# A change to a kernel

A Trainium2 kernel in Tile for eight cores. Each change is traced through the code before it is run; then its result is given, and at the end why.

## The inputs

From the reference program:

~~~python
kernel_name = 'mk_hybrid_d1_jaxref_r8_4687b9'
~~~

The reference program's inputs, by name, type and shape, before any split over the cores:

~~~text
L0_attn_a_inputs: bfloat16 [2, 1024, 512]
L0_attn_a_conv_w: bfloat16 [3, 512, 384]
L0_attn_a_conv_b: bfloat16 [384]
L0_attn_a_wq: bfloat16 [128, 16, 64]
L0_attn_a_bq: bfloat16 [16, 64]
L0_attn_a_wk: bfloat16 [128, 16, 64]
L0_attn_a_bk: bfloat16 [16, 64]
L0_attn_a_wv: bfloat16 [128, 16, 64]
L0_attn_a_bv: bfloat16 [16, 64]
L0_attn_a_wo: bfloat16 [16, 64, 128]
L0_attn_a_bo: bfloat16 [128]
L0_attn_a_proj_w: bfloat16 [128, 512]
L0_attn_a_proj_b: bfloat16 [512]
L0_attn_b_weight_qkv: bfloat16 [6144, 512]
L0_attn_b_weight_proj: bfloat16 [512, 4096]
L0_ffn_gate_w: bfloat16 [16, 512]
L0_ffn_u: bfloat16 [896, 512]
L0_ffn_g: bfloat16 [896, 512]
L0_ffn_d: bfloat16 [512, 896]
~~~

## The kernel

This version passes the check below. Parts that the changes do not touch are left out, as marked.

~~~python
import heapq
import ml_dtypes
import numpy as np
import concourse.bass as bass
import concourse.tile as tile
from concourse import mybir
from concourse.libnrt import PhysicalAddress, get_dma_mask_from_physical, logical_to_physical_core_id
from concourse.masks import make_identity
BF = mybir.dt.bfloat16
H = mybir.dt.float16
F32 = mybir.dt.float32
U32 = mybir.dt.uint32
ALU = mybir.AluOpType
AF = mybir.ActivationFunctionType
AX = mybir.AxisListType
ET = mybir.EngineType
GROUPS = [list(range(8))]
EPS = 1e-5
NEG = -1e9
def input_shard_spec():
    return {}
DVE, ACT, POOL = "DVE", "ACT", "POOL"
# ... lines 23 to 32 left out
    def __init__(self):
        self.t = None
        self.waiting = []
class Schedule:
    def __init__(self):
        self.t, self.live, self.seq = 0.0, 0, 0
        self.free = {DVE: 0.0, ACT: 0.0, POOL: 0.0}
        self.todo = {DVE: [], ACT: [], POOL: []}
        self.booked = {DVE: (0.0, 0), ACT: (0.0, 0), POOL: (0.0, 0)}
        self.heap = []
        self.fill = None
    def push(self, at, fn):
        self.seq += 1
        heapq.heappush(self.heap, (at, self.seq, fn))
    def chain(self, delay, ops, ev=None, free=0, gap=190.0, urgent=0, after=None):
        ops = list(ops)
        def run(i, at):
            eng, ns, fn = ops[i][:3]
            fn()
            done = at + (ops[i][3] if len(ops[i]) > 3 else ns)
            end = at + ns
            if urgent > 1 and i + 1 < len(ops):
                self.booked[ops[i + 1][0]] = done + 130.0, -urgent
            self.free[eng] = end
            self.push(end + 0.01, lambda: self.dispatch(eng, end))
            if i + 1 < len(ops):
                self.push(done + 130.0, lambda: ready(i + 1, done + 130.0))
                return
            if ev is not None:
                ev.t = done + 180.0
                for go in ev.waiting:
                    go()
            if free:
                self.push(done, lambda: self.release(free))
        def ready(i, at):
            eng = ops[i][0]
            self.seq += 1
            heapq.heappush(self.todo[eng], (-urgent, self.seq, ops[i][1], lambda t: run(i, t)))
            if self.free[eng] <= at:
                self.dispatch(eng, at)
        def begin():
            at = t0 if after is None else max(t0, after.t - 50.0)
            self.push(at, lambda: ready(0, at))
        t0 = self.t + delay + gap
        if after is None or after.t is not None:
            begin()
        else:
            after.waiting.append(begin)
    def dispatch(self, eng, at):
        if self.todo[eng] and self.free[eng] <= at:
            prio, _, ns, fn = self.todo[eng][0]
            book, level = self.booked[eng]
            if prio > level and at < book < at + ns - 200.0:
                self.push(book + 0.01, lambda: self.dispatch(eng, book + 0.01))
                return
            heapq.heappop(self.todo[eng])
            fn(at)
    def release(self, k):
        self.live -= k
    def advance(self):
        while self.heap and self.heap[0][0] <= self.t:
            heapq.heappop(self.heap)[2]()
    def run(self, streams):
        st = [dict(g=g, ready=self.t, wait=None) for g in streams]
        while st or self.heap:
            self.advance()
            if not st and not self.heap:
                break
            for s in st:
                if s["wait"] is not None and s["wait"].t is not None:
                    s["ready"] = max(s["ready"], s["wait"].t)
                    s["wait"] = None
            live = [s for s in st if s["wait"] is None]
            now = [s for s in live if s["ready"] <= self.t]
            if not now or self.live > 6:
                times = [s["ready"] for s in live if s["ready"] > self.t] + [h[0] for h in self.heap[:1]]
                assert times, f"streams wait for each other: {self.t} {self.live} {[s['g'].__name__ for s in st]}"
                t = max(self.t, min(times))
                if self.fill is not None and st and self.live <= 6 and t - self.t > 150.0:
                    self.fill(min(512, int((t - self.t) * 1.6)))
                self.t = t
                continue
            s = now[0]
            try:
                y = next(s["g"])
            except StopIteration:
                st.remove(s)
                continue
            if isinstance(y, Event):
                s["wait"] = y
            elif isinstance(y, tuple):
                s["ready"] = max(self.t, y[1])
            else:
                self.t += y
                s["ready"] = self.t
def cols(n):
    return n / 1.95
def kernel(tc, ins, outs):
    nc = tc.nc
# ... lines 132 to 145 left out
    ):
        class Region:
            def __init__(self, at=0):
                self.at = at
            def tile(self, shape, dt, name):
                t = sh.tile(shape, dt, name=name, offset=self.at)
                n = int(np.prod(shape[1:])) * mybir.dt.size(dt)
                self.at += (n + 31) // 32 * 32
                return t
        aa, ab = Region(), Region()
        S = Schedule()
        chain = S.chain
        def bank(dt=F32, n=512):
            S.live += 1
            return pp.tile([128, n], dt, name="bank", tag="bank")
        cw = aa.tile([128, 12, 384], BF, name="cw")
        cwv = ins["L0_attn_a_conv_w"][:, :, :].rearrange("k (c p) f -> p (k c) f", p=128)
        def load_cw(eng, k):
            eng.dma_start(out=cw[:, 4 * k : 4 * k + 4, :], in_=cwv[:, 4 * k : 4 * k + 4, :])
        xb = wp_.tile([128, 2, 512], BF, name="xb")
        xh = wp_.tile([4, 512], BF, name="xh")
        msk = wp_.tile([4, 1], F32, name="msk")
        cf = wp_.tile([128, 768], BF, name="cf")
        bst = wp_.tile([11, 128], BF, name="bst")
        bsv = wp_.tile([9, 128], BF, name="bsv")
        def load_x(n):
            nc.sync.dma_start(out=xb[:, n, :], in_=x_in[n, bass.ds(pid * 128, 128), :])
# ... lines 173 to 175 left out
        def load_heads(eng, dst, nm):
            eng.dma_start(out=dst, in_=ins["L0_attn_a_" + nm][:, :].rearrange("(c a) e -> c (a e)", a=2))
# ... lines 178 to 197 left out
        for nm in ("wq", "wk", "wv"):
# ... lines 199 to 201 left out
            t = aa.tile([128, 1024], BF, name=nm)
# ... lines 203 to 206 left out
        wo = aa.tile([128, 8, 128], BF, name="wo")
# ... lines 208 to 210 left out
        pw = wp_.tile([128, 512], BF, name="pw")
        nc.sync.dma_start(out=pw[:], in_=ins["L0_attn_a_proj_w"][:, :])
        pb = wp_.tile([1, 512], BF, name="pb")
        nc.sync.dma_start(out=pb[:], in_=ins["L0_attn_a_proj_b"][:].unsqueeze(0))
        gate = wp_.tile([128, 4, 16], BF, name="gate")
        nc.sync.dma_start_transpose(gate[:], ins["L0_ffn_gate_w"][:, :])
        gw = wp_.tile([128, 4, 896], BF, name="gw")
        uw = wp_.tile([128, 4, 896], BF, name="uw")
        dw = wp_.tile([128, 7, 512], BF, name="dw")
# ... lines 220 to 223 left out
        for g in range(8):
            t = wp_.tile([128, 4, 768], BF, name=f"qkvT{g}")
            nc.sync.dma_start_transpose(t[:], ins["L0_attn_b_weight_qkv"][g * 768 : (g + 1) * 768, :])
            qkvT.append(t)
        for g in range(8):
            t = wp_.tile([128, 4, 512], BF, name=f"wpT{g}")
            nc.sync.dma_start_transpose(t[:], ins["L0_attn_b_weight_proj"][:, g * 512 : (g + 1) * 512])
            wpT.append(t)
        mhalf = wp_.tile([128, 4], F32, name="mhalf")
        nc.vector.memset(mhalf[:], -0.5)
        ones = wp_.tile([128, 512], BF, name="ones")
        nc.vector.memset(ones[:], 1.0)
        ident = wp_.tile([128, 128], BF, name="ident")
        make_identity(nc, ident[:])
        idh = wp_.tile([128, 128], H, name="idh")
        nc.gpsimd.tensor_copy(idh[:], ident[:])
        mpad = [aa.tile([128, 128], H, name=f"mpad{i}") for i in range(4)]
        for i in range(4):
            nc.gpsimd.memset(mpad[i][:], 0.0)
        vaug = aa.tile([128, 2, 16, 65], H, name="vaug")
        nc.gpsimd.memset(vaug[:, :, :, 64:65], 1.0)
        warm = wp_.tile([128, 1], F32, name="warm")
        nc.scalar.activation(warm[:], mhalf[:, 0:1], AF.Exp)
        xnT = aa.tile([128, 4, 2, 130], H, name="xnT")
        xhn = aa.tile([4, 512], H, name="xhn")
        kT = [aa.tile([128, 8, 128], H, name=f"kT{n}") for n in range(2)]
        qT = [aa.tile([128, 8, 128], H, name=f"qT{n}") for n in range(2)]
        xc = [aa.tile([128, 3, 128], H, name=f"xc{n}") for n in range(2)]
        osb = [aa.tile([128, 1024], H, name=f"osb{n}") for n in range(2)]
        oT = [aa.tile([128, 8, 128], H, name=f"oT{n}") for n in range(2)]
        over = Region()
        pT = [(over if i < 2 else aa).tile([128, 8, 128], H, name=f"pT{i}") for i in range(4)]
        mT = [aa.tile([128, 128], H, name=f"mT{i}") for i in range(4)]
        wpad = [ap_.tile([128, 128], H, name=f"wpad{n}") for n in range(2)]
        exq = wp_.tile([128, 896], BF, name="exq")
        x1 = [ap_.tile([128, 512], F32, name=f"x1_{n}") for n in range(2)]
        x2 = [ap_.tile([128, 512], F32, name=f"x2_{n}") for n in range(2)]
        x3 = [ap_.tile([128, 512], F32, name=f"x3_{n}") for n in range(2)]
        mine = [ap_.tile([128, 512], BF, name=f"mine{n}") for n in range(2)]
        bT = wp_.tile([128, 11], F32, name="bT")
        bTb = wp_.tile([128, 9], H, name="bTb")
        b8 = wp_.tile([128, 11], F32, name="b8")
        bo2 = wp_.tile([128, 1], F32, name="bo2")
        yT = ab.tile([128, 4, 2, 128], H, name="yT")
        xd = ab.tile([128, 4, 128], H, name="xd")
        v0 = ab.tile([128, 8, 128], H, name="v0")
        v1 = ab.tile([128, 8, 128], H, name="v1")
        kd = ab.tile([128, 8, 128], H, name="kd")
        vs = ab.tile([128, 8, 128], H, name="vs")
        vd = ab.tile([128, 8, 128], H, name="vd")
        wps = ab.tile([128, 8, 512], H, name="wps")
        tv = ab.tile([128, 32, 128], H, name="tv")
        every = [ab.tile([128, 8, 512], BF, name=f"every{n}") for n in range(2)]
        qs = [ab.tile([128, 4, 128], H, name=f"qs{i}") for i in range(8)]
        def events(k):
            return [Event() for _ in range(k)]
        def ln_ops(n, xt, xn, mask=None, P=128, src=None):
            st = rp.tile([128, 6], F32, name="st")
            mv = rp.tile([128, 2], F32, name="mv")
            ve = rp.tile([128, 1], F32, name="ve")
            rs = rp.tile([128, 1], F32, name="rs")
            def var():
                if mask is None:
                    nc.vector.tensor_scalar_add(ve[:P], mv[:P, 1:2], EPS)
                else:
                    nc.vector.tensor_scalar(ve[:P], mv[:P, 1:2], EPS, mask, ALU.add, ALU.add)
            def scale():
                nc.vector.tensor_scalar(xn, xt if src is None else src, mv[:P, 0:1], rs[:P], ALU.subtract,
                                        ALU.mult)
            return [
                (DVE, 602, lambda: nc.vector.bn_stats(st[:P], xt)),
                (DVE, 75, lambda: nc.vector.bn_aggr(mv[:P], st[:P])),
                (DVE, 70, var),
                (POOL, 505, lambda: nc.gpsimd.tensor_tensor(rs[:P], ve[:P], mhalf[:P, 0:1], op=ALU.pow)),
                (DVE, 456, scale),
            ]
        def res_ln_ops(n, add, x, xn):
            return [(DVE, 602, lambda: add(slice(0, 512)))] + ln_ops(n, x[:], xn[:])
        def xn_tile(n):
            return rp.tile([128, 512], H, name=f"xn{n}")
        def s_T(xn, dst, ev_in, ev_out):
            yield ev_in
            pt = bank(H, 1024)
            for h in range(4):
                nc.tensor.transpose(pt[:, h * 128 : (h + 1) * 128], xn[:, h * 128 : (h + 1) * 128], idh[:])
            chain(cols(512), [(ACT, 478, lambda: nc.scalar.copy(dst, pt[:, 0:512].rearrange("p (c t) -> p c t", c=4)))],
                  ev_out, 1, urgent=1)
            yield cols(512)
        order = tc.manual_schedule(engines={ET.PE, ET.DVE, ET.Activation, ET.Pool})
        order.__enter__()
        pwarm = bank()
        for i in range(10):
            nc.tensor.matmul(pwarm[:], ones[:, 0:128], ones[:], start=True, stop=True)
        S.live = 0
        S.t = 3400.0
        def keep_clock(n):
            p = pp.tile([128, 512], F32, name="bank", tag="bank")
            nc.tensor.matmul(p[:, 0:n], ones[:, 0:128], ones[:, 0:n], start=True, stop=True)
        S.fill = keep_clock
        ev_n0, ev_T0, ev_c = events(2), events(2), [events(3) for _ in range(2)]
        ev_nh, ev_h, ev_b = Event(), Event(), Event()
        xn0 = [xn_tile(n) for n in range(2)]
        chain(0.0, ln_ops(1, xb[:, 1, :], xn0[1][:]), ev_n0[1], gap=500.0, urgent=5)
        chain(0.0, ln_ops(0, xb[:, 0, :], xn0[0][:]), ev_n0[0], gap=2300.0)
        chain(0.0, ln_ops(2, xh[:], xhn[:], msk[:], 4), ev_nh, gap=1780.0, urgent=3)
        def gconst():
            for n in range(2):
                nc.gpsimd.memset(wpad[n][:], 0.0)
            nc.gpsimd.memset(exq[:], 1.0)
            nc.gpsimd.affine_select(exq[:], exq[:], pattern=[[1, 896]], base=0, channel_multiplier=-56,
                                    compare_op=ALU.is_ge, fill=0.0)
            nc.gpsimd.affine_select(exq[:], exq[:], pattern=[[-1, 896]], base=55, channel_multiplier=56,
                                    compare_op=ALU.is_ge, fill=0.0)
        ev_x = Event()
        chain(0.0, [(POOL, 2800, gconst)], gap=5000.0)
        def s_halo():
            yield ev_nh
            pth = bank(H, 1024)
            for h in range(4):
                nc.tensor.transpose(pth[:, h * 4 : h * 4 + 4], xhn[:, h * 128 : (h + 1) * 128], idh[0:4, 0:4])
            pthv = pth[:, 0:16].rearrange("p (c s n) -> p c s n", c=4, s=2)
            def put():
                nc.vector.tensor_copy(xnT[:, :, :, 0], pthv[:, :, 0, :])
                nc.vector.tensor_copy(xnT[:, :, :, 129], pthv[:, :, 1, :])
            chain(200.0, [(DVE, 150, put)], ev_h, 1, urgent=2)
            yield 200.0
        def s_bias():
            yield "at", 7300.0
            pbt = bank(BF, 1024)
            nc.tensor.transpose(pbt[:, 0:11], bst[:, :], ident[0:11, 0:11])
            def put():
                nc.vector.tensor_copy(bT[:], pbt[:, 0:11])
                nc.vector.tensor_scalar_mul(b8[:, 0:1], bT[:, 0:1], 0.125)
                nc.vector.tensor_scalar_mul(b8[:, 3:11], bT[:, 3:11], 0.125)
            chain(100.0, [(DVE, 300, put)], ev_b, 1, urgent=0)
            yield 100.0
        def s_bo():
            yield "at", 11500.0
            pbt = bank(BF, 1024)
            nc.tensor.transpose(pbt[:, 0:9], bsv[:, :], ident[0:9, 0:9])
            ev = Event()
            chain(100.0, [(DVE, 75, lambda: nc.vector.tensor_copy(bTb[:], pbt[:, 0:9]))], ev, 1)
            yield 100.0
            yield ev
            pbo = bank()
            for c in range(8):
                nc.tensor.matmul(pbo[:, 0:1], wo[:, c, :], bTb[:, c : c + 1], start=(c == 0), stop=(c == 7))
            chain(250.0, [(DVE, 70, lambda: nc.vector.tensor_add(bo2[:], pbo[:, 0:1], bTb[:, 8:9]))], None, 1)
            yield 250.0
        def s_conv(n):
            yield ev_T0[n]
            if n == 0:
                yield ev_h
                yield ev_b
            pcs = [bank() for _ in range(3)]
            for k in (1, 0, 2):
                if k == 0:
                    yield ev_h
                    yield ev_b
                if k == 2:
                    yield "at", 6700.0
                for c in range(3):
                    for h in range(4):
                        nc.tensor.matmul(pcs[c][:, 0:128], cw[:, 4 * k + h, c * 128 : (c + 1) * 128],
                                         xnT[:, h, n, k : k + 128], start=(k == 1 and h == 0), stop=(k == 2 and h == 3))
                    if k == 2:
                        sc_, bias = (0.125, b8[:, 0:1]) if c == 0 else (1.0, bT[:, c : c + 1])
                        chain(cols(512), [(ACT, 250, lambda c=c, sc_=sc_, bias=bias: nc.scalar.activation(
                            xc[n][:, c, :], pcs[c][:, 0:128], AF.Identity, bias=bias, scale=sc_))], ev_c[n][c], 1,
                              urgent=max(0, n + 1))
                    yield cols(512)
        ev_q, ev_k = [events(2) for _ in range(2)], [events(2) for _ in range(2)]
        ev_v = [events(2) for _ in range(2)]
        def s_qkv(n):
            def v(hh):
                pv = bank()
                nc.tensor.matmul(pv[:], xc[n][:, 2, :], wv[:, hh * 512 : (hh + 1) * 512], start=True, stop=True)
                chain(cols(512), [(ACT, 478, lambda: nc.scalar.copy(
                    vaug[:, n, hh * 8 : hh * 8 + 8, 0:64], pv[:].rearrange("p (h e) -> p h e", e=64)))],
                    ev_v[n][hh], 1)
            for hf in range(2):
                cs = slice(4 * hf, 4 * hf + 4)
                yield ev_c[n][0]
                if n == 1 and hf == 0:
                    yield "at", 7600.0
                pq = bank()
                for j in range(4):
                    c = 4 * hf + j
                    nc.tensor.matmul(pq[:, j * 128 : (j + 1) * 128], wq[:, c * 128 : (c + 1) * 128], xc[n][:, 0, :],
                                     start=True, stop=True)
                chain(cols(512), [(DVE, 600, lambda pq=pq, cs=cs: nc.vector.tensor_tensor(
                    qT[n][:, cs, :], pq[:].rearrange("p (a t) -> p a t", a=4),
                    b8[:, 3 + cs.start : 3 + cs.stop].unsqueeze(2).to_broadcast([128, 4, 128]), op=ALU.add))],
                    ev_q[n][hf], 1, urgent=max(0, n - 1))
                yield cols(512)
                yield ev_c[n][1]
                if n == 1 and hf == 0:
                    yield "at", 8400.0
                pk = bank()
                for j in range(4):
                    c = 4 * hf + j
                    nc.tensor.matmul(pk[:, j * 128 : (j + 1) * 128], wk[:, c * 128 : (c + 1) * 128], xc[n][:, 1, :],
                                     start=True, stop=True)
                chain(cols(512), [(ACT, 478, lambda pk=pk, cs=cs: nc.scalar.copy(
                    kT[n][:, cs, :], pk[:].rearrange("p (a t) -> p a t", a=4)))], ev_k[n][hf], 1,
                      urgent=n)
                yield cols(512)
            for hh in range(2):
                yield ev_c[n][2]
                yield "at", 9800.0
                v(hh)
                yield cols(512)
        ev_m, ev_e = [events(2) for _ in range(2)], [events(2) for _ in range(2)]
        ev_p, ev_o = [[events(2) for _ in range(2)] for _ in range(2)], [events(2) for _ in range(2)]
        ev_s = [events(2) for _ in range(2)]
        LO, HI = slice(0, 64), slice(64, 128)
        def s_score(n):
            for hf in range(2):
                i = 2 * n + hf
                yield ev_q[n][hf]
                yield ev_k[n][hf]
                sb = [bank(), bank()]
                mask(sb, 0)
                for j in range(4):
                    for s, r in zip(sb, (LO, HI)):
                        nc.tensor.matmul(s[:, j * 128 : (j + 1) * 128], qT[n][r, 4 * hf + j, :],
                                         kT[n][r, 4 * hf + j, :], start=False, stop=(j == 3))
                def mx(z, s=sb, i=i):
                    nc.vector.tensor_reduce(out=mpad[i][:, 64 * z : 64 * z + 4],
                                            in_=s[z][:].rearrange("p (a b) -> p a b", a=4),
                                            axis=AX.X, op=ALU.max, negate=True)
                pe = cols(1024) + 216.0
                chain(pe, [(DVE, 600, lambda mx=mx: (mx(0), S.release(1)), 470), (DVE, 600, lambda mx=mx: mx(1))],
                      ev_m[n][hf], 1, urgent=max(0, n - 2))
                yield pe
        def s_max(n):
            for hf in range(2):
                i = 2 * n + hf
                yield ev_m[n][hf]
                pm = bank(H, 1024)
                nc.tensor.transpose(pm[:, 0:128], mpad[i][:], idh[:])
                chain(cols(128), [(DVE, 131, lambda i=i, pm=pm: nc.vector.tensor_copy(mT[i][:], pm[:, 0:128]))],
                      ev_e[n][hf], 1, urgent=1)
                yield cols(128)
        def s_exp(n):
            for hf in range(2):
                i = 2 * n + hf
                yield ev_e[n][hf]
                sb = [bank(), bank()]
                mask(sb, 1)
                for j in range(4):
                    for s, r, o in zip(sb, (LO, HI), (0, 64)):
                        nc.tensor.matmul(s[:, j * 128 : (j + 1) * 128],
                                         ident[r, o + j : o + j + 1].to_broadcast([64, 128]), mT[i][r, :],
                                         start=False, stop=False)
                for j in range(4):
                    for s, r in zip(sb, (LO, HI)):
                        nc.tensor.matmul(s[:, j * 128 : (j + 1) * 128], kT[n][r, 4 * hf + j, :],
                                         qT[n][r, 4 * hf + j, :], start=False, stop=(j == 3))
                pe = cols(1536) + 216.0
                for z, s in enumerate(sb):
                    chain(pe, [(ACT, 478, lambda i=i, z=z, s=s: nc.scalar.activation(
                        pT[i][:, 4 * z : 4 * z + 4, :], s[:].rearrange("p (a b) -> p a b", a=4), AF.Exp))],
                        ev_p[n][hf][z], 1, urgent=1)
                if i == 1:
                    chain(pe, [(ACT, 1380, lambda: nc.scalar.activation(warm[:], mhalf[:, 0:1], AF.Silu))],
                          urgent=3, gap=1200.0)
                yield pe
        def s_pv(n):
            for hf in range(2):
                i = 2 * n + hf
                ob = osb[n][:].rearrange("p (b a z e) -> p b a z e", b=2, a=4, z=2)
                for z in range(2):
                    yield ev_p[n][hf][z]
                    yield ev_v[n][hf]
                    o = bank()
                    for j in range(4):
                        nc.tensor.matmul(o[:, j * 65 : j * 65 + 65], pT[i][:, 4 * z + j, :],
                                         vaug[:, n, 8 * hf + 2 * j + z, :], start=True, stop=True)
                    ov = o[:, 0:260].rearrange("p (a e) -> p a e", e=65)
                    rc = rp.tile([128, 4, 1], F32, name="rc")
                    chain(cols(260), [
                        (DVE, 90, lambda rc=rc, ov=ov: nc.vector.reciprocal(rc[:], ov[:, :, 64:65])),
                        (DVE, 335, lambda rc=rc, ov=ov, d=ob[:, hf, :, z, :]: nc.vector.tensor_tensor(
                            d, ov[:, :, 0:64], rc[:].to_broadcast([128, 4, 64]), op=ALU.mult)),
                    ], ev_o[n][hf] if z else None, 1, urgent=3)
                    yield cols(260)
        ev_x1 = events(2)
        xn1 = [xn_tile(n) for n in range(2)]
        def s_out(n):
            ev_oT, ev_o2 = events(2), Event()
            for hf in range(2):
                yield ev_o[n][hf]
                pt = bank(H, 1024)
                for c in range(4):
                    cc = 4 * hf + c
                    nc.tensor.transpose(pt[:, c * 128 : (c + 1) * 128], osb[n][:, cc * 128 : (cc + 1) * 128], idh[:])
                chain(cols(512), [(ACT, 478, lambda hf=hf, pt=pt: nc.scalar.copy(
                    oT[n][:, 4 * hf : 4 * hf + 4, :], pt[:, 0:512].rearrange("p (c t) -> p c t", c=4)))],
                    ev_oT[hf], 1, urgent=2)
                yield cols(512)
            po = None
            for hf in range(2):
                yield ev_oT[hf]
                po = po or bank()
                for c in range(4 * hf, 4 * hf + 4):
                    nc.tensor.matmul(po[:, 0:128], wo[:, c, :], oT[n][:, c, :], start=(c == 0), stop=(c == 7))
                if hf:
                    oT2 = rp.tile([128, 128], H, name="oT2")
                    chain(cols(512), [(DVE, 200, lambda: nc.vector.tensor_scalar_add(oT2[:], po[:, 0:128], bo2[:]))],
                          ev_o2, 1, urgent=1)
                yield cols(512)
            py = bank()
            nc.tensor.matmul(py[:], ident[:], xb[:, n, :], start=True, stop=False)
            nc.tensor.matmul(py[:], ones[0:1, 0:128], pb[:], start=False, stop=False)
            yield cols(1024)
            yield ev_o2
            nc.tensor.matmul(py[:], oT2[:], pw[:], start=False, stop=True)
            ops = ln_ops(n, py[:], xn1[n][:], src=x1[n][:])
            ops.insert(1, (ACT, 478, lambda: (nc.scalar.copy(x1[n][:], py[:]), S.release(1)), -130.0))
            chain(cols(512), ops, ev_x1[n], urgent=0)
            yield cols(512)
        CH = ((0, 4), (4, 7))
        class Ffn:
            def __init__(self, n, xn, ev_x):
                self.n, self.xn, self.ev_x = n, xn, ev_x
                self.ev_T, self.ev_h = Event(), events(2)
                self.ev_g, self.ev_g0 = Event(), Event()
                self.ev_sg, self.ev_sw = events(2), events(2)
                self.sgs = [rp.tile([128, 512], H, name=f"sg{n}") for _ in range(2)]
                self.sw = [rp.tile([128, 512], H, name=f"sw{n}") for _ in range(2)]
            def head(self):
                n = self.n
                xT = self.xT = r1.tile([128, 4, 128], H, name="xT" + str(n))
                yield from s_T(self.xn, xT[:], self.ev_x, self.ev_T)
                yield self.ev_T
                pl = bank()
                for h in range(4):
                    nc.tensor.matmul(pl[:, 0:16], xT[:, h, :], gate[:, h, :], start=(h == 0), stop=(h == 3))
                m8 = rp.tile([128, 8], F32, name="m8")
                nb = rp.tile([128, 1], F32, name="nb")
                th = rp.tile([128, 16], F32, name="th")
                mk = rp.tile([128, 16], F32, name="mk")
                def bias():
                    nc.vector.tensor_scalar(nb[:], m8[:, 0:1], m8[:, 1:2], -0.5, ALU.add, ALU.mult)
                    nc.vector.tensor_scalar(mk[:], pl[:, 0:16], m8[:, 1:2], 0.5, ALU.is_ge, ALU.mult)
                chain(50.0, [
                    (DVE, 81, lambda: nc.vector.max(m8[:], pl[:, 0:16])),
                    (DVE, 270, bias, 130),
                    (ACT, 158, lambda: nc.scalar.activation(th[:], pl[:, 0:16], AF.Tanh, bias=nb[:])),
                    (DVE, 85, lambda: nc.vector.scalar_tensor_tensor(
                        out=wpad[n][:, 0:16], in0=th[:], scalar=1.0, in1=mk[:], op0=ALU.add, op1=ALU.mult)),
                ], self.ev_g, 1, urgent=0)
                self.ev_g0.t = S.t + 50.0
                yield 50.0
            def spread(self):
                n, sgs, sw, ev_sg = self.n, self.sgs, self.sw, self.ev_sg
                yield self.ev_g
                wT = rp.tile([128, 128], H, name=f"wT{n}")
                ex1 = r1.tile([128, 384], H, name="ex")
                ev_w = Event()
                pwT = bank(H, 1024)
                nc.tensor.transpose(pwT[:, 0:128], wpad[n][:], idh[:])
                chain(cols(128), [(ACT, 158, lambda: nc.scalar.copy(wT[:], pwT[:, 0:128]))], ev_w, 1, urgent=1)
                yield cols(128)
                yield ev_w
                for i, (lo, hi) in enumerate(CH):
                    yield ev_sg[i]
                    p = bank()
                    for c in range(lo, hi):
                        o = slice((c - lo) * 128, (c - lo + 1) * 128)
                        nc.tensor.matmul(p[:, o], exq[:, c * 128 : (c + 1) * 128], wT[:], start=True, stop=True)
                    if i == 0:
                        ops = [(DVE, 600, lambda p=p: nc.vector.tensor_mul(sw[0][:], sgs[0][:], p[:]))]
                    else:
                        ops = [(ACT, 371, lambda p=p: nc.scalar.copy(ex1[:], p[:, 0:384])),
                               (DVE, 250, lambda: nc.vector.tensor_mul(sw[1][:, 0:384], sgs[1][:, 0:384], ex1[:]))]
                    chain(cols((hi - lo) * 128), ops, self.ev_sw[i], 1, urgent=2)
                    yield cols((hi - lo) * 128)
            def up(self):
                n = self.n
                yield self.ev_g0
                xT = self.xT
                hh = self.hh = r1.tile([128, 7, 128], H, name="hh" + str(n))
                W = [(hi - lo) * 128 for lo, hi in CH]
                sgs, sw, ev_sg, ev_sw = self.sgs, self.sw, self.ev_sg, self.ev_sw
                def chunk(p, wt, i, c):
                    o = slice((c - CH[i][0]) * 128, (c - CH[i][0] + 1) * 128)
                    for h in range(4):
                        nc.tensor.matmul(p[:, o], wt[:, h, c * 128 : (c + 1) * 128], xT[:, h, :],
                                         start=(h == 0), stop=(h == 3))
                def silu(i, pg):
                    chain(cols(512), [(ACT, 110 + 0.72 * W[i], lambda: nc.scalar.activation(
                        sgs[i][:, 0 : W[i]], pg[:, 0 : W[i]], AF.Silu))], ev_sg[i], 1)
                def hid(i, pu):
                    lo, hi = CH[i]
                    chain(cols(512), [(DVE, 70 + 1.04 * W[i], lambda: nc.vector.tensor_mul(
                        hh[:, lo:hi, :].rearrange("p c t -> p (c t)"), sw[i][:, 0 : W[i]], pu[:, 0 : W[i]]))],
                        self.ev_h[i], 1, urgent=3, after=ev_sw[i])
                for wt, done in ((gw, silu), (uw, hid)):
                    for i, (lo, hi) in enumerate(CH):
                        p = bank()
                        for c in range(lo, hi):
                            chunk(p, wt, i, c)
                            if c == hi - 1:
                                done(i, p)
                            yield cols(512)
            def down(self, xt, dst, parts=1, xn=None, ev=None):
                w = 512 // parts
                sl = [slice(f0, f0 + w) for f0 in range(0, 512, w)]
                for fs in sl:
                    yield self.ev_h[0]
                    py = bank()
                    for c in range(4):
                        nc.tensor.matmul(py[:, fs], self.hh[:, c, :], dw[:, c, fs], start=(c == 0), stop=False)
                    yield cols(4 * w)
                    yield self.ev_h[1]
                    for c in range(4, 7):
                        nc.tensor.matmul(py[:, fs], self.hh[:, c, :], dw[:, c, fs], start=False, stop=(c == 6))
                    if xn is not None:
                        ops = res_ln_ops(self.n, lambda h, py=py: (nc.vector.tensor_add(
                            dst[:, h], py[:, h], xt[:, h]), S.release(1)), dst, xn)
                    else:
                        ops = [(DVE, 70 + 1.04 * w, lambda fs=fs, py=py: (
                            nc.vector.tensor_add(dst[:, fs], py[:, fs], xt[:, fs]), S.release(1)))]
                    chain(cols(3 * w), ops, ev, urgent=2)
                    yield cols(3 * w)
        sc = 0.5 / float(np.sqrt(128.0))
        ev_x2, ev_y, ev_x3 = events(2), events(2), events(2)
        xn2 = [xn_tile(n) for n in range(2)]
        xn3 = [xn_tile(n) for n in range(2)]
        ev_xd, ev_kd, ev_v0, ev_v1, ev_vd = Event(), events(2), events(2), events(2), events(2)
        ev_qs, ev_pr, ev_sc, ev_tv, ev_w = events(8), events(8), events(8), events(8), events(8)
        f1 = [Ffn(n, xn1[n], ev_x1[n]) for n in range(2)]
        f2 = [Ffn(n, xn3[n], ev_x3[n]) for n in range(2)]
        QKV = [25600.0 + 2968.0 * g + 700.0 for g in range(8)]
        WP = [48400.0 + 2072.0 * g + 700.0 for g in range(8)]
        def s_down1(n):
            yield from f1[n].down(x1[n], x2[n], 1, xn2[n], ev_x2[n])
        def s_y(n):
            yield from s_T(xn2[n], yT[:, :, n, :], ev_x2[n], ev_y[n])
        def proj4(dst, lo, rhs, off, ev):
            yield "at", QKV[lo + 3]
            p = bank()
# ... lines 668 to 673 left out
            yield cols(2048)
        def s_kd():
            yield ev_y[1]
            yield ev_y[0]
            chain(0.0, [(DVE, 335, lambda: nc.vector.tensor_sub(xd[:], yT[:, :, 0, :], yT[:, :, 1, :]))], ev_xd,
                  gap=0.0)
            yield ev_xd
            for i in range(2):
                yield from proj4(kd, 4 * i, lambda h: xd[:, h, :], 512, ev_kd[i])
        def s_v(n, dst, ev):
            yield ev_y[n]
            for i in range(2):
                yield from proj4(dst, 4 * i, lambda h: yT[:, h, n, :], 640, ev[i])
        def s_vd():
            for i in range(2):
                yield ev_v0[i]
                yield ev_v1[i]
                gs = slice(4 * i, 4 * i + 4)
                chain(0.0, [
                    (DVE, 335, lambda gs=gs: nc.vector.tensor_sub(vd[:, gs, :], v0[:, gs, :], v1[:, gs, :])),
                ], ev_vd[i], gap=0.0, urgent=1)
                chain(0.0, [
                    (DVE, 335, lambda gs=gs: nc.vector.tensor_add(vs[:, gs, :], v0[:, gs, :], v1[:, gs, :])),
                ], ev_vs[i], gap=700.0)
        ev_vs = events(2)
        def s_q():
            yield ev_y[1]
            for g in range(8):
                yield "at", QKV[g]
                p = bank()
                for j in range(4):
                    for h in range(4):
                        nc.tensor.matmul(p[:, j * 128 : (j + 1) * 128], qkvT[g][:, h, j * 128 : (j + 1) * 128],
                                         yT[:, h, 1, :], start=(h == 0), stop=(h == 3))
                chain(cols(2048), [(ACT, 478, lambda g=g, p=p: nc.scalar.copy(
                    qs[g][:], p[:].rearrange("p (a t) -> p a t", a=4)))], ev_qs[g], 1)
                yield cols(2048)
        prs = [None] * 8
        def s_prod():
            for g in range(8):
                yield ev_qs[g]
                yield ev_kd[g // 4]
                if g >= 3:
                    yield ev_sc[g - 3]
                prs[g] = rp.tile([128, 4, 128], H, name="prd", bufs=3)
                chain(0.0, [(DVE, 335, lambda g=g: nc.vector.tensor_tensor(
                    prs[g][:], qs[g][:], kd[:, g, :].unsqueeze(1).to_broadcast([128, 4, 128]), op=ALU.mult))],
                    ev_pr[g], gap=0.0, urgent=2)
        def s_scale():
            for g in range(8):
                yield ev_pr[g]
                yield ev_vd[g // 4]
                pd = bank()
                nc.tensor.matmul(pd[:], ones[:, 0:128], prs[g][:].rearrange("p a t -> p (a t)"), start=True, stop=True)
                tt = rp.tile([128, 4, 128], H, name="tt")
                ev_sc[g].t = S.t + cols(512)
                chain(cols(512), [
                    (ACT, 478, lambda tt=tt, pd=pd: (nc.scalar.activation(
                        tt[:], pd[:].rearrange("p (a t) -> p a t", a=4), AF.Tanh, scale=sc), S.release(1))),
                    (DVE, 335, lambda g=g, tt=tt: nc.vector.tensor_tensor(
                        tv[:, 4 * g : 4 * g + 4, :], tt[:], vd[:, g, :].unsqueeze(1).to_broadcast([128, 4, 128]),
                        op=ALU.mult)),
                ], ev_tv[g], urgent=1)
                yield cols(512)
        def s_presum():
            yield ev_y[1]
            for g in range(8):
                yield "at", WP[g] + 800.0
                eng, ns, e = (POOL, 1105, nc.gpsimd) if g % 2 == 0 else (DVE, 335, nc.vector)
                o = wps[:, g, :]
                ops = [(eng, ns, lambda e=e, o=o, g=g, j=j: e.tensor_add(o, o if j > 1 else wpT[g][:, 0, :], wpT[g][:, j, :]))
                       for j in range(1, 4)]
                if g == 6:
                    ops.append((POOL, 200, lambda: [nc.gpsimd.memset(e[:, 0, 0:1], 0.0) for e in every]))
                chain(0.0, ops, ev_w[g], gap=0.0)
        def s_pa():
            pa = None
            for g in range(8):
                yield ev_v0[g // 4]
                yield ev_w[g]
                pa = pa or bank()
                nc.tensor.matmul(pa[:], v0[:, g, :], wps[:, g, :], start=(g == 0), stop=(g == 7))
                if g == 7:
                    chain(cols(512), res_ln_ops(0, lambda h: (nc.vector.tensor_add(
                        x3[0][:, h], pa[:, h], x2[0][:, h]), S.release(1)), x3[0], xn3[0]), ev_x3[0])
                yield cols(512)
        def s_p():
            yield ev_tv[0]
            pb_ = bank()
            for g in range(8):
                yield "at", WP[g]
                yield ev_tv[g]
                for j in range(4):
                    nc.tensor.matmul(pb_[:], tv[:, 4 * g + j, :], wpT[g][:, j, :],
                                     start=(g == 0 and j == 0), stop=False)
                yield cols(2048)
            for g in range(8):
                yield ev_w[g]
                yield ev_vs[g // 4]
                nc.tensor.matmul(pb_[:], vs[:, g, :], wps[:, g, :], start=False, stop=(g == 7))
                if g == 7:
                    chain(cols(512), res_ln_ops(1, lambda h: (nc.vector.scalar_tensor_tensor(
                        out=x3[1][:, h], in0=pb_[:, h], scalar=0.5, in1=x2[1][:, h], op0=ALU.mult, op1=ALU.add),
                        S.release(1)), x3[1], xn3[1]), ev_x3[1], urgent=0)
                yield cols(512)
        S.run([
            s_max(1),
            s_scale(),
            s_down1(0),
            s_halo(),
            s_v(1, v1, ev_v1),
            s_qkv(1),
            s_y(0),
            s_bo(),
            s_bias(),
            f2[0].head(),
            s_conv(1),
            s_kd(),
            s_T(xn0[0], xnT[:, :, 0, 1:129], ev_n0[0], ev_T0[0]),
            s_presum(),
            f2[0].spread(),
            s_exp(0),
            s_pv(0),
            s_pa(),
            s_T(xn0[1], xnT[:, :, 1, 1:129], ev_n0[1], ev_T0[1]),
            s_y(1),
            f2[1].spread(),
            s_down1(1),
            f2[1].down(x3[1], mine[1], 2),
            s_pv(1),
            f1[0].head(),
            s_out(0),
            s_score(1),
            s_exp(1),
            f2[1].head(),
            s_v(0, v0, ev_v0),
            s_prod(),
            f1[1].spread(),
            s_vd(),
            f2[0].down(x3[0], mine[0]),
            f1[1].head(),
            f1[0].spread(),
            s_q(),
            s_out(1),
            f1[0].up(),
            s_p(),
            f2[0].up(),
            f1[1].up(),
            s_conv(0),
            s_score(0),
            f2[1].up(),
            s_max(0),
            s_qkv(0),
        ])
        order.__exit__(None, None, None)
        pieces = [(0, slice(0, 512)), (1, slice(0, 256)), (1, slice(256, 512))]
        with tc.collective(replica_groups=GROUPS, shared_outs=[e[:] for e in every], sems=len(pieces)) as cc:
# ... lines 831 to 855 left out
~~~

## The check

Each version is built for the chip and then run in the instruction-level simulator with its race detector on. The run must end, and the outputs must be finite and agree with the reference within bounds. A version can fail by a data race, a semaphore race, a deadlock, NaN or inf, wrong values, a read of memory that it has not written, or a refusal by the build. The simulator fills memory that was never written with NaN and refuses most reads of bytes that still belong to an earlier tile. Tile gives a tile its slot at its first write; tiles of one tag take their slots in the order in which the code first writes them, while other ready work may be reordered; a deadlock over slots is found when the kernel is built.

## Change 1, to the kernel above

~~~diff
--- before.py
+++ after.py
@@ -41,6 +41,7 @@
         self.booked = {DVE: (0.0, 0), ACT: (0.0, 0), POOL: (0.0, 0)}
         self.heap = []
         self.fill = None
+        self.half = self.next_half = False
     def push(self, at, fn):
         self.seq += 1
         heapq.heappush(self.heap, (at, self.seq, fn))
@@ -87,6 +88,9 @@
                 return
             heapq.heappop(self.todo[eng])
             fn(at)
+    def half_rows(self):
+        self.next_half = True
+        return 0.0 if self.half else 108.0
     def release(self, k):
         self.live -= k
     def advance(self):
@@ -123,6 +127,9 @@
             elif isinstance(y, tuple):
                 s["ready"] = max(self.t, y[1])
             else:
+                if self.half and not self.next_half:
+                    y += 108.0
+                self.half, self.next_half = self.next_half, False
                 self.t += y
                 s["ready"] = self.t
 def cols(n):
@@ -307,7 +314,7 @@
             for h in range(4):
                 nc.tensor.transpose(pt[:, h * 128 : (h + 1) * 128], xn[:, h * 128 : (h + 1) * 128], idh[:])
             chain(cols(512), [(ACT, 478, lambda: nc.scalar.copy(dst, pt[:, 0:512].rearrange("p (c t) -> p c t", c=4)))],
-                  ev_out, 1, urgent=1)
+                  ev_out, 1, urgent=3)
             yield cols(512)
         order = tc.manual_schedule(engines={ET.PE, ET.DVE, ET.Activation, ET.Pool})
         order.__enter__()
@@ -323,7 +330,7 @@
         ev_n0, ev_T0, ev_c = events(2), events(2), [events(3) for _ in range(2)]
         ev_nh, ev_h, ev_b = Event(), Event(), Event()
         xn0 = [xn_tile(n) for n in range(2)]
-        chain(0.0, ln_ops(1, xb[:, 1, :], xn0[1][:]), ev_n0[1], gap=500.0, urgent=5)
+        chain(0.0, ln_ops(1, xb[:, 1, :], xn0[1][:]), ev_n0[1], gap=500.0, urgent=4)
         chain(0.0, ln_ops(0, xb[:, 0, :], xn0[0][:]), ev_n0[0], gap=2300.0)
         chain(0.0, ln_ops(2, xh[:], xhn[:], msk[:], 4), ev_nh, gap=1780.0, urgent=3)
         def gconst():
@@ -345,7 +352,7 @@
             def put():
                 nc.vector.tensor_copy(xnT[:, :, :, 0], pthv[:, :, 0, :])
                 nc.vector.tensor_copy(xnT[:, :, :, 129], pthv[:, :, 1, :])
-            chain(200.0, [(DVE, 150, put)], ev_h, 1, urgent=2)
+            chain(200.0, [(DVE, 150, put)], ev_h, 1, urgent=1)
             yield 200.0
         def s_bias():
             yield "at", 7300.0
@@ -355,8 +362,9 @@
                 nc.vector.tensor_copy(bT[:], pbt[:, 0:11])
                 nc.vector.tensor_scalar_mul(b8[:, 0:1], bT[:, 0:1], 0.125)
                 nc.vector.tensor_scalar_mul(b8[:, 3:11], bT[:, 3:11], 0.125)
-            chain(100.0, [(DVE, 300, put)], ev_b, 1, urgent=0)
+            chain(100.0, [(DVE, 300, put)], ev_b, 1, urgent=1)
             yield 100.0
+        ev_bo = Event()
         def s_bo():
             yield "at", 11500.0
             pbt = bank(BF, 1024)
@@ -368,7 +376,7 @@
             pbo = bank()
             for c in range(8):
                 nc.tensor.matmul(pbo[:, 0:1], wo[:, c, :], bTb[:, c : c + 1], start=(c == 0), stop=(c == 7))
-            chain(250.0, [(DVE, 70, lambda: nc.vector.tensor_add(bo2[:], pbo[:, 0:1], bTb[:, 8:9]))], None, 1)
+            chain(250.0, [(DVE, 70, lambda: nc.vector.tensor_add(bo2[:], pbo[:, 0:1], bTb[:, 8:9]))], ev_bo, 1)
             yield 250.0
         def s_conv(n):
             yield ev_T0[n]
@@ -390,7 +398,7 @@
                         sc_, bias = (0.125, b8[:, 0:1]) if c == 0 else (1.0, bT[:, c : c + 1])
                         chain(cols(512), [(ACT, 250, lambda c=c, sc_=sc_, bias=bias: nc.scalar.activation(
                             xc[n][:, c, :], pcs[c][:, 0:128], AF.Identity, bias=bias, scale=sc_))], ev_c[n][c], 1,
-                              urgent=max(0, n + 1))
+                              urgent=max(0, n - 2))
                     yield cols(512)
         ev_q, ev_k = [events(2) for _ in range(2)], [events(2) for _ in range(2)]
         ev_v = [events(2) for _ in range(2)]
@@ -414,7 +422,7 @@
                 chain(cols(512), [(DVE, 600, lambda pq=pq, cs=cs: nc.vector.tensor_tensor(
                     qT[n][:, cs, :], pq[:].rearrange("p (a t) -> p a t", a=4),
                     b8[:, 3 + cs.start : 3 + cs.stop].unsqueeze(2).to_broadcast([128, 4, 128]), op=ALU.add))],
-                    ev_q[n][hf], 1, urgent=max(0, n - 1))
+                    ev_q[n][hf], 1, urgent=n)
                 yield cols(512)
                 yield ev_c[n][1]
                 if n == 1 and hf == 0:
@@ -426,7 +434,7 @@
                                      start=True, stop=True)
                 chain(cols(512), [(ACT, 478, lambda pk=pk, cs=cs: nc.scalar.copy(
                     kT[n][:, cs, :], pk[:].rearrange("p (a t) -> p a t", a=4)))], ev_k[n][hf], 1,
-                      urgent=n)
+                      urgent=max(0, n - 1))
                 yield cols(512)
             for hh in range(2):
                 yield ev_c[n][2]
@@ -452,9 +460,9 @@
                     nc.vector.tensor_reduce(out=mpad[i][:, 64 * z : 64 * z + 4],
                                             in_=s[z][:].rearrange("p (a b) -> p a b", a=4),
                                             axis=AX.X, op=ALU.max, negate=True)
-                pe = cols(1024) + 216.0
+                pe = cols(1024) + S.half_rows()
                 chain(pe, [(DVE, 600, lambda mx=mx: (mx(0), S.release(1)), 470), (DVE, 600, lambda mx=mx: mx(1))],
-                      ev_m[n][hf], 1, urgent=max(0, n - 2))
+                      ev_m[n][hf], 1, urgent=n)
                 yield pe
         def s_max(n):
             for hf in range(2):
@@ -480,14 +488,14 @@
                     for s, r in zip(sb, (LO, HI)):
                         nc.tensor.matmul(s[:, j * 128 : (j + 1) * 128], kT[n][r, 4 * hf + j, :],
                                          qT[n][r, 4 * hf + j, :], start=False, stop=(j == 3))
-                pe = cols(1536) + 216.0
+                pe = cols(1536) + S.half_rows()
                 for z, s in enumerate(sb):
                     chain(pe, [(ACT, 478, lambda i=i, z=z, s=s: nc.scalar.activation(
                         pT[i][:, 4 * z : 4 * z + 4, :], s[:].rearrange("p (a b) -> p a b", a=4), AF.Exp))],
-                        ev_p[n][hf][z], 1, urgent=1)
+                        ev_p[n][hf][z], 1, urgent=0)
                 if i == 1:
                     chain(pe, [(ACT, 1380, lambda: nc.scalar.activation(warm[:], mhalf[:, 0:1], AF.Silu))],
-                          urgent=3, gap=1200.0)
+                          urgent=1, gap=1200.0)
                 yield pe
         def s_pv(n):
             for hf in range(2):
@@ -506,7 +514,7 @@
                         (DVE, 90, lambda rc=rc, ov=ov: nc.vector.reciprocal(rc[:], ov[:, :, 64:65])),
                         (DVE, 335, lambda rc=rc, ov=ov, d=ob[:, hf, :, z, :]: nc.vector.tensor_tensor(
                             d, ov[:, :, 0:64], rc[:].to_broadcast([128, 4, 64]), op=ALU.mult)),
-                    ], ev_o[n][hf] if z else None, 1, urgent=3)
+                    ], ev_o[n][hf] if z else None, 1, urgent=2)
                     yield cols(260)
         ev_x1 = events(2)
         xn1 = [xn_tile(n) for n in range(2)]
@@ -531,7 +539,7 @@
                 if hf:
                     oT2 = rp.tile([128, 128], H, name="oT2")
                     chain(cols(512), [(DVE, 200, lambda: nc.vector.tensor_scalar_add(oT2[:], po[:, 0:128], bo2[:]))],
-                          ev_o2, 1, urgent=1)
+                          ev_o2, 1, urgent=2, after=ev_bo)
                 yield cols(512)
             py = bank()
             nc.tensor.matmul(py[:], ident[:], xb[:, n, :], start=True, stop=False)
@@ -541,7 +549,7 @@
             nc.tensor.matmul(py[:], oT2[:], pw[:], start=False, stop=True)
             ops = ln_ops(n, py[:], xn1[n][:], src=x1[n][:])
             ops.insert(1, (ACT, 478, lambda: (nc.scalar.copy(x1[n][:], py[:]), S.release(1)), -130.0))
-            chain(cols(512), ops, ev_x1[n], urgent=0)
+            chain(cols(512), ops, ev_x1[n], urgent=1)
             yield cols(512)
         CH = ((0, 4), (4, 7))
         class Ffn:
@@ -598,7 +606,7 @@
                     else:
                         ops = [(ACT, 371, lambda p=p: nc.scalar.copy(ex1[:], p[:, 0:384])),
                                (DVE, 250, lambda: nc.vector.tensor_mul(sw[1][:, 0:384], sgs[1][:, 0:384], ex1[:]))]
-                    chain(cols((hi - lo) * 128), ops, self.ev_sw[i], 1, urgent=2)
+                    chain(cols((hi - lo) * 128), ops, self.ev_sw[i], 1, urgent=0)
                     yield cols((hi - lo) * 128)
             def up(self):
                 n = self.n
@@ -646,7 +654,7 @@
                     else:
                         ops = [(DVE, 70 + 1.04 * w, lambda fs=fs, py=py: (
                             nc.vector.tensor_add(dst[:, fs], py[:, fs], xt[:, fs]), S.release(1)))]
-                    chain(cols(3 * w), ops, ev, urgent=2)
+                    chain(cols(3 * w), ops, ev, urgent=3)
                     yield cols(3 * w)
         sc = 0.5 / float(np.sqrt(128.0))
         ev_x2, ev_y, ev_x3 = events(2), events(2), events(2)
@@ -691,7 +699,7 @@
                 gs = slice(4 * i, 4 * i + 4)
                 chain(0.0, [
                     (DVE, 335, lambda gs=gs: nc.vector.tensor_sub(vd[:, gs, :], v0[:, gs, :], v1[:, gs, :])),
-                ], ev_vd[i], gap=0.0, urgent=1)
+                ], ev_vd[i], gap=0.0, urgent=2)
                 chain(0.0, [
                     (DVE, 335, lambda gs=gs: nc.vector.tensor_add(vs[:, gs, :], v0[:, gs, :], v1[:, gs, :])),
                 ], ev_vs[i], gap=700.0)
@@ -718,7 +726,7 @@
                 prs[g] = rp.tile([128, 4, 128], H, name="prd", bufs=3)
                 chain(0.0, [(DVE, 335, lambda g=g: nc.vector.tensor_tensor(
                     prs[g][:], qs[g][:], kd[:, g, :].unsqueeze(1).to_broadcast([128, 4, 128]), op=ALU.mult))],
-                    ev_pr[g], gap=0.0, urgent=2)
+                    ev_pr[g], gap=0.0, urgent=0)
         def s_scale():
             for g in range(8):
                 yield ev_pr[g]
@@ -733,7 +741,7 @@
                     (DVE, 335, lambda g=g, tt=tt: nc.vector.tensor_tensor(
                         tv[:, 4 * g : 4 * g + 4, :], tt[:], vd[:, g, :].unsqueeze(1).to_broadcast([128, 4, 128]),
                         op=ALU.mult)),
-                ], ev_tv[g], urgent=1)
+                ], ev_tv[g], urgent=0)
                 yield cols(512)
         def s_presum():
             yield ev_y[1]
@@ -774,56 +782,56 @@
                 if g == 7:
                     chain(cols(512), res_ln_ops(1, lambda h: (nc.vector.scalar_tensor_tensor(
                         out=x3[1][:, h], in0=pb_[:, h], scalar=0.5, in1=x2[1][:, h], op0=ALU.mult, op1=ALU.add),
-                        S.release(1)), x3[1], xn3[1]), ev_x3[1], urgent=0)
+                        S.release(1)), x3[1], xn3[1]), ev_x3[1], urgent=1)
                 yield cols(512)
         S.run([
+            f2[0].down(x3[0], mine[0]),
+            s_presum(),
+            f1[0].head(),
+            s_score(0),
+            s_exp(1),
+            s_y(1),
+            s_kd(),
+            s_prod(),
+            s_T(xn0[1], xnT[:, :, 1, 1:129], ev_n0[1], ev_T0[1]),
+            s_pa(),
+            f2[0].head(),
+            s_v(1, v1, ev_v1),
+            s_pv(0),
+            f1[0].spread(),
+            s_pv(1),
+            f2[1].down(x3[1], mine[1], 2),
+            s_halo(),
+            s_qkv(1),
+            f2[1].head(),
+            f2[1].spread(),
+            s_score(1),
             s_max(1),
+            s_out(0),
+            s_v(0, v0, ev_v0),
+            s_down1(1),
+            f2[0].spread(),
             s_scale(),
+            s_conv(1),
+            f2[1].up(),
+            s_out(1),
+            f1[1].spread(),
+            s_y(0),
+            f1[0].up(),
+            s_exp(0),
+            s_max(0),
+            s_p(),
+            s_vd(),
+            f1[1].head(),
+            s_qkv(0),
+            s_bo(),
             s_down1(0),
-            s_halo(),
-            s_v(1, v1, ev_v1),
-            s_qkv(1),
-            s_y(0),
-            s_bo(),
-            s_bias(),
-            f2[0].head(),
-            s_conv(1),
-            s_kd(),
-            s_T(xn0[0], xnT[:, :, 0, 1:129], ev_n0[0], ev_T0[0]),
-            s_presum(),
-            f2[0].spread(),
-            s_exp(0),
-            s_pv(0),
-            s_pa(),
-            s_T(xn0[1], xnT[:, :, 1, 1:129], ev_n0[1], ev_T0[1]),
-            s_y(1),
-            f2[1].spread(),
-            s_down1(1),
-            f2[1].down(x3[1], mine[1], 2),
-            s_pv(1),
-            f1[0].head(),
-            s_out(0),
-            s_score(1),
-            s_exp(1),
-            f2[1].head(),
-            s_v(0, v0, ev_v0),
-            s_prod(),
-            f1[1].spread(),
-            s_vd(),
-            f2[0].down(x3[0], mine[0]),
-            f1[1].head(),
-            f1[0].spread(),
-            s_q(),
-            s_out(1),
-            f1[0].up(),
-            s_p(),
-            f2[0].up(),
             f1[1].up(),
             s_conv(0),
-            s_score(0),
-            f2[1].up(),
-            s_max(0),
-            s_qkv(0),
+            s_bias(),
+            s_T(xn0[0], xnT[:, :, 0, 1:129], ev_n0[0], ev_T0[0]),
+            f2[0].up(),
+            s_q(),
         ])
         order.__exit__(None, None, None)
         pieces = [(0, slice(0, 512)), (1, slice(0, 256)), (1, slice(256, 512))]
~~~

### Trace

1. Hunks, in order.
- `Schedule`: fields `half`, `next_half`, method `half_rows`, and a 108.0 correction on numeric yields. Estimated time only.
- `urgent` changes: `s_T` 1→3 (ACT copy), first LN 5→4, halo put 2→1, bias put 0→1, conv ACT 1 or 2→0, q add, k copy, score max, exp, Silu warm, pv 3→2, x1 LN 0→1, `spread` 2→0, `down` 2→3, `vd` 1→2, prod 2→0, scale 1→0, x3[1] LN 0→1.
- `s_bo` signals a new `ev_bo`; the oT2 chain in `s_out` takes `after=ev_bo`.
- `pe` in score and exp becomes `cols(..) + S.half_rows()`.
- `S.run` list permuted. No shape, tag, bank size, index or dtype changes.

2. Is any stream lost or doubled in the permuted list? Old and new both hold s_max, s_exp, s_pv, s_out, s_score, s_conv, s_qkv, s_y, s_down1 and s_T for n = 0 and 1, f1/f2 head, spread and up for each n, both f2 downs, s_v twice, and one each of s_halo, s_bias, s_bo, s_kd, s_presum, s_pa, s_prod, s_scale, s_vd, s_q, s_p. That is 47 either way.

3. What can a changed order break? The calls `fn()` inside `run` and the matmuls inside streams are emitted in virtual-time order, and Tile derives dependencies from that order. Semaphores therefore follow any order. The remaining dangers are a reader emitted ahead of its writer, overlaid tiles used in the wrong order, and slots held across a cycle.

4. Is `half_rows` sound? It sets `next_half` and returns 108.0, or 0.0 when the previous numeric step was also half-row. `yield pe` then runs `self.half, self.next_half = self.next_half, False`. First use: pe = 525+108, half becomes True. Next ordinary step: `y += 108.0`, half False. Two in a row: the second adds 0 and half stays True. Tuple and Event yields skip the branch. No event time goes backwards, and no memory is touched.

5. bo2. Before, `tensor_add(bo2...)` was emitted with no event, and oT2's add relied on time. Now `ev_bo` is created before `s_bo` and passed as that chain's `ev`. In `chain`, `after.t is not None` begins at once, otherwise `after.waiting.append(begin)`, and `run` calls `go()` for each waiter after its `fn()`. Begin is at max(t0, done+130). Both s_out instances can append. The final matmul of s_out still stands behind `yield ev_o2`, which oT2's chain sets. Could the wait be circular? s_bo never waits for s_out. This edge strengthens the order.

6. Readers of conv. `bT` and `b8` are read by conv ACT ops created after `yield ev_b`; conv(0) yields ev_h and ev_b first, conv(1) before k == 0. Columns 0 and 129 of xnT are read only for k = 0 and 2, after ev_h. k = 1 reads 1:129, which s_T wrote under ev_T0[n]. Lower urgency on the puts only moves these events later.

7. Are there events signalled by one chain while another also writes? pv signals `ev_o[n][hf] if z else None`, so z=0's write into osb must be emitted before z=1's. Both have urgency 2. z=1's chain is created at least cols(260)=133 later, and the heap orders equal urgency by `seq`, so z=0's reciprocal goes first and its multiply becomes ready first. Booking cannot reverse this: `prio > level` is -2 > -2, false. Order kept. Score's two max ops lie in one chain, with ev_m after the last. In conv each ev_c[n][c] has its own chain; q, k and v likewise.

8. Overlay: `over` starts at 0, as do `aa` and `ab`, so pT[0], pT[1] (2048 bytes each) lie on cw (9216 bytes). Could exp(0) write pT[0] before conv(1) reads cw? LN 1 starts about 3900 and ends near 6130; s_T gives ev_T0[1] near 7400; conv(1) k=1 runs to about 8200, then ev_h/ev_b near 8500, ending near 10100. exp(0) needs conv(0), q, k, score, max and a transpose in series; conv(0) itself needs ev_T0[0] near 9200, and conv(1) stands ahead of conv(0) in the list. pT[0] cannot come before roughly 13000. It follows conv(1) by a wide margin.

9. Second overlay: yT (2048 bytes at 0) on pT[0]. Could y(1) be emitted while pv(0) still reads pT[0]? y(1) needs x2[1], thus out(1), fourteen up chunks (about 3.7 us), spread and down. pv(0) hf 0 needs only exp(0) and v(0), and stands early in the list. The first projection is held until `QKV[0]` = 26300, v0/v1/kd until QKV[3] = 35204. The gap is several microseconds, though no event states it; a residual risk.

10. Slots. Banks: a step runs only with `live` ≤ 6. conv takes three, score and exp two. At conv(0)'s start conv(1) holds three and perhaps one more, so 7 at most. With conv at urgency 0, ACT releases come later, but qkv needs ev_c and so cannot pile up. A hold over spread: two pu banks per n wait for `ev_sw`, four in all, with at most one or two py: spread can still take its bank at 6. No stall of streams appears.

11. `prd`, bufs=3: prod g ≥ 3 yields ev_sc[g-3], set after the matmul reading prs[g-3] is emitted. At g=3 three tiles are out and the first is already read. Urgency 0 does not matter.

12. `tt`: could a third tanh precede the first multiply now that it has urgency 0? With vd created at c, tanh 0 goes near c+967, multiply 0 becomes ready c+1575, tanh 2 not before c+1923. Competing DVE work (vs add, prod 3) is over by about c+1370. Two live at most. The buffer count of `rp` is in the left out lines.

13. `ex`, in r1 and shared by both n: the second ACT copy must not overtake the first DVE multiply in a cycle. The copies depend on Silu of chunk 1; `f1[0].up()` stands ahead of `f1[1].up()`, so when both are ready one finishes seven gate chunks before the other starts, over 1.8 us apart. The multiply needs 371+130 plus DVE waiting. Even at urgency 0 it fits.

14. LN tiles st, mv, ve, rs: the first three chains keep their relative ranks (4 > 3 > 0), so their interleave is as good as unchanged. x1 at 1 and x2 at 3 change who goes first; each chain is short. The rc tiles have one urgency among themselves, lower than before against `down` only.

15. wpad and exq: gconst becomes ready at 8400 on POOL; the first head write to wpad comes after s_out, far later, and no new POOL work stands before it. exq is read later still, in spread.

16. Weighing. No new operand or memory; every moved reader has an event except the overlays, where microseconds separate the uses. The riskiest new access is oT2's read of bo2 in a different order, closed by `after=ev_bo`. The remaining chance of failure is a slot cycle at build, from urgency changes on `ex`, `tt` or `rc`, with the buffer count unseen. The forecast is a pass.

Verdict before the run: it passes the check (chance of passing: 82 in 100).

### Result

The version passed the check.

## Why change 1 passed

A near version read memory that it had not written, or went out of bounds:

~~~text
concourse.bass_interp.WorkerFailure: Worker process crashed during simulation: 1 (exit code 1), 2 (exit code 1), 3 (exit code 1), 4 (exit code 1), 5 (exit code 1), 6 (exit code 1), 7 (exit code 1), 8 (exit code 1)
Worker 1 raised RuntimeError: Attempt to read data for sbuf tensor bo2_243 (id: 83) accessed memory that's uninitialized
(The other workers' errors are in this exception's `raised`, and on stderr.)
~~~

From that version to this one (the hunks that bear on the fault; 11 others are left out):

~~~diff
--- before.py
+++ after.py
@@ -363,6 +363,7 @@
                 nc.vector.tensor_scalar_mul(b8[:, 0:1], bT[:, 0:1], 0.125)
                 nc.vector.tensor_scalar_mul(b8[:, 3:11], bT[:, 3:11], 0.125)
-            chain(100.0, [(DVE, 300, put)], ev_b, 1, urgent=0)
+            chain(100.0, [(DVE, 300, put)], ev_b, 1, urgent=1)
             yield 100.0
+        ev_bo = Event()
         def s_bo():
             yield "at", 11500.0
@@ -376,5 +377,5 @@
             for c in range(8):
                 nc.tensor.matmul(pbo[:, 0:1], wo[:, c, :], bTb[:, c : c + 1], start=(c == 0), stop=(c == 7))
-            chain(250.0, [(DVE, 70, lambda: nc.vector.tensor_add(bo2[:], pbo[:, 0:1], bTb[:, 8:9]))], None, 1)
+            chain(250.0, [(DVE, 70, lambda: nc.vector.tensor_add(bo2[:], pbo[:, 0:1], bTb[:, 8:9]))], ev_bo, 1)
             yield 250.0
         def s_conv(n):
@@ -539,5 +540,5 @@
                     oT2 = rp.tile([128, 128], H, name="oT2")
                     chain(cols(512), [(DVE, 200, lambda: nc.vector.tensor_scalar_add(oT2[:], po[:, 0:128], bo2[:]))],
-                          ev_o2, 1, urgent=1)
+                          ev_o2, 1, urgent=2, after=ev_bo)
                 yield cols(512)
             py = bank()
@@ -782,54 +783,54 @@
                     chain(cols(512), res_ln_ops(1, lambda h: (nc.vector.scalar_tensor_tensor(
                         out=x3[1][:, h], in0=pb_[:, h], scalar=0.5, in1=x2[1][:, h], op0=ALU.mult, op1=ALU.add),
-                        S.release(1)), x3[1], xn3[1]), ev_x3[1], urgent=3)
+                        S.release(1)), x3[1], xn3[1]), ev_x3[1], urgent=1)
                 yield cols(512)
         S.run([
-            s_vd(),
+            f2[0].down(x3[0], mine[0]),
             s_presum(),
+            f1[0].head(),
+            s_score(0),
+            s_exp(1),
+            s_y(1),
+            s_kd(),
+            s_prod(),
+            s_T(xn0[1], xnT[:, :, 1, 1:129], ev_n0[1], ev_T0[1]),
+            s_pa(),
+            f2[0].head(),
+            s_v(1, v1, ev_v1),
+            s_pv(0),
+            f1[0].spread(),
+            s_pv(1),
+            f2[1].down(x3[1], mine[1], 2),
+            s_halo(),
+            s_qkv(1),
+            f2[1].head(),
+            f2[1].spread(),
             s_score(1),
-            s_pv(0),
-            f2[0].down(x3[0], mine[0]),
-            s_T(xn0[1], xnT[:, :, 1, 1:129], ev_n0[1], ev_T0[1]),
-            f2[1].spread(),
-            s_exp(1),
-            f2[1].up(),
-            s_y(1),
-            f1[1].head(),
-            s_halo(),
             s_max(1),
             s_out(0),
-            s_pv(1),
-            s_v(1, v1, ev_v1),
-            f2[1].head(),
-            s_prod(),
+            s_v(0, v0, ev_v0),
+            s_down1(1),
+            f2[0].spread(),
+            s_scale(),
+            s_conv(1),
+            f2[1].up(),
+            s_out(1),
+            f1[1].spread(),
+            s_y(0),
+            f1[0].up(),
             s_exp(0),
+            s_max(0),
+            s_p(),
+            s_vd(),
+            f1[1].head(),
             s_qkv(0),
-            f2[1].down(x3[1], mine[1], 2),
-            f2[0].head(),
-            f1[1].spread(),
-            f2[0].spread(),
-            s_conv(1),
-            s_kd(),
+            s_bo(),
+            s_down1(0),
+            f1[1].up(),
+            s_conv(0),
+            s_bias(),
+            s_T(xn0[0], xnT[:, :, 0, 1:129], ev_n0[0], ev_T0[0]),
             f2[0].up(),
-            s_y(0),
-            s_v(0, v0, ev_v0),
-            s_qkv(1),
-            s_conv(0),
-            s_max(0),
-            s_scale(),
-            s_score(0),
-            f1[0].head(),
-            s_down1(1),
-            s_out(1),
-            s_down1(0),
-            s_pa(),
             s_q(),
-            f1[0].spread(),
-            s_T(xn0[0], xnT[:, :, 0, 1:129], ev_n0[0], ev_T0[0]),
-            f1[0].up(),
-            s_bias(),
-            s_bo(),
-            f1[1].up(),
-            s_p(),
         ])
         order.__exit__(None, None, None)
~~~

The place that could most easily break is oT2's `tensor_scalar_add(oT2[:], po[:, 0:128], bo2[:])`. Chains are emitted in estimated-time order, and a read emitted before the write of its tile gets no dependency on that write. Here the `s_bo` chain signals `ev_bo`, and the oT2 chain has `after=ev_bo`: if `after.t` is still None, `begin` goes into `after.waiting`, and `run` calls it only after `tensor_add(bo2...)` has been emitted. So the read follows the write in any list order, since `s_bo` itself never waits for `s_out`.

The near version lacks those lines: bo2's chain passes `None`, the oT2 chain has no `after`, and its list puts `s_bo()` third from last. The scheduler takes `now[0]`, so a late entry is served last when several are ready. Its run stopped with "bo2_243 ... uninitialized". The message names the tile, not the reader; oT2's add is the only printed reader. That the list position made the write late is likely.

The kernel before this change lacked the event too; its `s_bo()` stood eighth, ahead of both `s_out`, so time alone protected it. This version's list has `s_bo()` after both `s_out`, but the event holds. The rule comes from the code and the message.

On a chip. No chip run of this version is shown, and a pass in the simulator leaves that open.

The trace in hindsight. Step 5 decided it. Step 6, "Lower urgency on the puts": halo goes 2→1, but bias rises 0→1. Step 10, "7 at most": the code does not bound it so; a three-bank conv step admitted at `live` 6 reaches 9. Step 14, "against `down` only": pv 3→2 also drops below `hid` (3), formerly a tie, and `vd` and oT2's add (1→2, a change that step 1's list omits) rise to a tie. Step 16, "every moved reader has an event except the overlays": exq and the zeroing of wpad have none; their gconst chain passes no event and `ev_x` goes unused in the printed code, as step 15's reliance on time shows. Steps 10, 12, 14 and 16 rested on unseen buffer counts; steps 8, 9, 12 and 13 on estimated times. The pass settles the overlay and slot-cycle doubts for this schedule only.

To carry over. When a hand-made scheduler's list or urgencies are permuted, check for each tile written in one stream and read in another that an event, not estimated time, puts the write's emission before the read's.
